# A change to a kernel

A Trainium2 kernel in raw Bass for eight cores. Each change is traced through the code before it is run; then its result is given, and at the end why.

## The inputs

From the reference program:

~~~python
kernel_name = 'mk_xattn_seq_d2_seqx_r8_12c2cf'
~~~

The reference program's inputs, by name, type and shape, before any split over the cores:

~~~text
x: float32 [8, 256, 256]
ctx_2048: float32 [8, 64, 256]
mask_BxS2_ik0: int32 [8, 64]
L0_xattn_ln1_scale: float32 [256]
L0_xattn_ln1_offset: float32 [256]
L0_xattn_wq1: float32 [256, 2048]
L0_xattn_bq1: float32 [2048]
L0_xattn_wk1: float32 [256, 2048]
L0_xattn_bk1: float32 [2048]
L0_xattn_wv1: float32 [256, 2048]
L0_xattn_bv1: float32 [2048]
L0_xattn_wo1: float32 [2048, 256]
L0_xattn_bo1: float32 [256]
L0_xattn_bias_k1: float32 [1, 1, 16, 128]
L0_xattn_bias_v1: float32 [1, 1, 16, 128]
L0_xattn_ln2_scale: float32 [256]
L0_xattn_ln2_offset: float32 [256]
L0_xattn_wq2: float32 [256, 2048]
L0_xattn_bq2: float32 [2048]
L0_xattn_wk2: float32 [256, 2048]
L0_xattn_bk2: float32 [2048]
L0_xattn_wv2: float32 [256, 2048]
L0_xattn_bv2: float32 [2048]
L0_xattn_wo2: float32 [2048, 256]
L0_xattn_bo2: float32 [256]
L0_xattn_bias_k2: float32 [1, 1, 16, 128]
L0_xattn_bias_v2: float32 [1, 1, 16, 128]
L0_xattn_ln_mlp_scale: float32 [256]
L0_xattn_ln_mlp_offset: float32 [256]
L0_xattn_w_fc1: float32 [256, 1024]
L0_xattn_b_fc1: float32 [1024]
L0_xattn_w_fc2: float32 [1024, 256]
L0_xattn_b_fc2: float32 [256]
L1_xattn_q_w: float32 [256, 256]
L1_xattn_q_b: float32 [256]
L1_xattn_kv_w: float32 [256, 512]
L1_xattn_kv_b: float32 [512]
L1_xattn_out_w: float32 [256, 256]
L1_xattn_out_b: float32 [256]
L1_xattn_postnorm_w: float32 [256]
L1_xattn_mlp_w1: float32 [256, 1024]
L1_xattn_mlp_b1: float32 [1024]
L1_xattn_mlp_w2: float32 [1024, 256]
L1_xattn_mlp_b2: float32 [256]
~~~

## The kernel

This version passes the check below. Parts that the changes do not touch are left out, as marked.

~~~python
from contextlib import ExitStack
from concourse import mybir
F32 = mybir.dt.float32
F32R = mybir.dt.float32r
BF16 = mybir.dt.bfloat16
I32 = mybir.dt.int32
ALU = mybir.AluOpType
ACT = mybir.ActivationFunctionType
AX = mybir.AxisListType
P = 128
B, Q, T, D = 8, 256, 64, 256
H, K = 16, 128
LAYERS = 2
DC = D // P
QT = Q // P
T1 = T + 1
GH = 4
NG = H // GH
G = LAYERS * NG
GW = GH * DC * P
KINDS = ("k", "v", "q", "o")
SLOTS = 4
GC = GH * T1
PAIRS = GH // 2
F = 4 * D
FC = F // P
H1, DH = 16, 16
HH = H1 // DC
PAIRS_1 = H1 // 2
PM = PAIRS_1 // DC
N1 = Q + T
LAT_1 = (0, N1 + T)
NR = Q + 2 * T
NORMS = 4
LN_EPS, RMS_EPS = 1e-5, 1e-6
MASKED = -1e30
PRODUCTS = [(0, 0), (0, 1), (1, 0)]
PAIR_ROWS = 2 * DH
ROWS = len(PRODUCTS) * PAIR_ROWS
ROW_MASK = ROWS
ROW_MAX = ROWS + 1
SINGLE = slice(ROWS, P)
KV, FOLD, LOG, VWB, TURN, AV = 0, 1, 3, 5, 6, 7
FC1, FC2 = 1, (0, 6)
CB = 5
QB, KB, VB = (7, 6), (0, 1), 4
LATB = (4, 5)
QS = (4, 6)
KS = ((2, 6), (4, 6))
MAXB, SECOND, CTXB, OUTB = 0, 4, 6, 7
TURN_MAX = (2, 3)
TURN_PV, TURN_ATTN = 2, 3
OUTB_LAST, YB, FREE = 1, (0, 7), 5
WARM_BANK = (KV, FREE)
TURNS = [("kv", 0), ("h", 0), ("kv", 1), ("kv", 2), ("p", 0), ("kv", 3), ("p", 1), ("kv", 4), ("p", 2), ("p", 3), ("kv", 5),
         ("h", 1), ("kv", 6), ("p", 4), ("p", 5), ("p", 7), ("h", 2)]
FC1_PASSES = [(0, 0), (1, 0), (0, 1)]
AHEAD, EARLY = 4, 2
LAG = 3
VALUES_BETWEEN = {5: (0, 0), 6: (0, 2), 7: (1, 0)}
VALUES_AFTER = {5: (0, 1), 7: (1, 1)}
WARM_UP = 10
WARM_NORM, WARM_TURN = (5, 8), 5
CONSTS = {}
_at = 0
for _name, _width in (("bk", LAYERS * H), ("bv", LAYERS * H), ("biask", LAYERS * H), ("biasv", LAYERS * H),
                      ("bq", LAYERS * H), ("norm", NORMS * 2 * DC), ("b1", 2 * FC), ("qb", DC), ("kb", DC), ("head", 2)):
    CONSTS[_name] = (_at, _at + _width)
    _at += _width
NCONST = _at
ROWS_BC = ("b2_0", "b2_1", "vb", "ob")
L1W = ("q", "k", "v", "o")
def build_program(nc, a, out):
    with ExitStack() as ctx:
        def sb(name, shape, dt=F32, c=ctx):
            return c.enter_context(nc.sbuf_tensor(name, shape, dt))
        sems = {}
        def sem(name):
            if name not in sems:
                sems[name] = ctx.enter_context(nc.semaphore(name))
            return sems[name]
        def wait(eng, name, value):
            if value > 0:
                eng.wait_ge(sem(name), value)
        ps = ctx.enter_context(nc.psum_tensor("ps", [P, 8, 512], F32))
        x_sb = sb("x_sb", [P, QT, D])
        ctxT = sb("ctxT", [P, DC, T])
        ident = sb("ident", [P, P])
        ones = sb("ones", [P, P])
        mhalf = sb("mhalf", [P, 1])
        consts = sb("consts", [P, NCONST])
        rows_bc = sb("rows_bc", [P, len(ROWS_BC), D])
        stats = sb("stats", [P, QT, 6])
        meanvar = sb("meanvar", [P, QT, 2])
        vareps = sb("vareps", [P, QT, 1])
        rstd = sb("rstd", [P, QT, 1])
        meansq = sb("meansq", [P, QT, 1])
        z_sb = sb("z_sb", [P, QT, D])
        hT = sb("hT", [P, DC, Q])
        hT_hi = sb("hT_hi", [P, DC, Q], F32R)
        hT_lo = sb("hT_lo", [P, DC, Q], F32R)
        ones_r = sb("ones_r", [P, P], F32R)
        warm = sb("warm", [P, 512], BF16)
        warm_act = sb("warm_act", [P, 1])
        mask_i = sb("mask_i", [P, T], I32)
        mask_f = sb("mask_f", [P, T])
        mask_g = sb("mask_g", [P, T])
        l1w = sb("l1w", [P, len(L1W), DC, D])
        mlp0 = ExitStack()
        w_hi0 = sb("w_hi0", [P, 2 * FC * D], F32R, c=mlp0)
        w_lo0 = sb("w_lo0", [P, 2 * FC * D], F32R, c=mlp0)
        mlp0.close()
        q_all = sb("q_all", [P, DC, Q])
        q_hi = sb("q_hi", [P, DC, Q], F32R)
        q_lo = sb("q_lo", [P, DC, Q], F32R)
        latT = sb("latT", [P, DC, Q])
        k_all = sb("k_all", [P, DC, Q])
        k_hi = sb("k_hi", [P, DC, NR], F32R)
        k_lo = sb("k_lo", [P, DC, NR], F32R)
        vlat = sb("vlat", [P, QT, H1, 2, DH])
        mx1 = sb("mx1", [P, QT, PAIRS_1, P - ROWS])
        attn = sb("attn", [P, DC, QT, P])
        aT = sb("aT", [P, DC, Q])
        squares = sb("squares", [P, QT, D])
        out_sb = sb("out_sb", [P, QT, D])
        ring_s = ExitStack()
        ring_0 = sb("ring_0", [P, len(KINDS), GW], c=ring_s)
        ring_s.close()
        Qst = sb("Qst", [P, PAIRS_1, Q], F32R)
        stacker = sb("stacker", [P, 4, PM, P], F32R)
        ring_1 = sb("ring_1", [P, len(KINDS), GW])
        ring_2x = ExitStack()
        ring_2 = sb("ring_2", [P, len(KINDS), GW], c=ring_2x)
        ring_3 = sb("ring_3", [P, len(KINDS), GW], c=ring_2x)
        ring_2x.close()
        w_hi1 = sb("w_hi1", [P, 2 * FC * D], F32R)
        w_lo1 = sb("w_lo1", [P, 2 * FC * D], F32R)
        ring = (ring_0, ring_1, ring_2, ring_3)
        part1 = ExitStack()
        bvd = sb("bvd", [P, LAYERS * H], c=part1)
        kT = sb("kT", [P, LAYERS * H, T1], c=part1)
        vT = sb("vT", [P, LAYERS * H, T], c=part1)
        kv_raw = sb("kv_raw", [P, 2, 2 * GH * T], c=part1)
        bqk = sb("bqk", [P, 2, GC], c=part1)
        bqk_hi = sb("bqk_hi", [P, NG, GC], F32R, c=part1)
        bqk_lo = sb("bqk_lo", [P, NG, GC], F32R, c=part1)
        WK_hi = sb("WK_hi", [P, NG, DC, GC], F32R, c=part1)
        WK_lo = sb("WK_lo", [P, NG, DC, GC], F32R, c=part1)
        VW_hi = sb("VW_hi", [P, NG, PAIRS, D], F32R, c=part1)
        VW_lo = sb("VW_lo", [P, NG, PAIRS, D], F32R, c=part1)
# ... lines 151 to 155 left out
        p_sb = sb("p_sb", [P, 2, QT, GC], c=part1)
        pn = sb("pn", [P, 2, QT, GH * T], c=part1)
        pT_hi = sb("pT_hi", [P, 2, PAIRS, Q], F32R, c=part1)
        pT_lo = sb("pT_lo", [P, 2, PAIRS, Q], F32R, c=part1)
        part1.close()
        part2 = ExitStack()
        xb = sb("xb", [P, QT, D], c=part2)
        lat = sb("lat", [P, QT, D], c=part2)
        hidden = ExitStack()
        gT = sb("gT", [P, FC, Q], c=hidden)
        gT_hi = sb("gT_hi", [P, FC, Q], F32R, c=hidden)
        gT_lo = sb("gT_lo", [P, FC, Q], F32R, c=hidden)
        hidden.close()
        plat = sb("plat", [P, 2, 2, 2 * QT + 1, Q], c=part2)
        pv_raw = sb("pv_raw", [P, NG, Q], c=part2)
        Kst = sb("Kst", [P, PAIRS_1, 2, N1], F32R, c=part2)
        single = sb("single", [P, 2, N1], c=part2)
        vctx = sb("vctx", [P, H1, 2, DH], c=part2)
        kctx = sb("kctx", [P, DC, T], c=part2)
        rsum = sb("rsum", [P, DC, QT, HH], c=part2)
        part2.close()
        block = ctx.enter_context(nc.Block())
        def out_bank(g):
            return OUTB if g < NG - 1 else OUTB_LAST
        def heads_at(e):
            return slice((1 - e) * T, (1 - e) * T + N1)
        def const(name, lo=0, hi=None):
            first, end = CONSTS[name]
            return consts[:, first + lo:(end if hi is None else first + hi)]
        def heads_of(g):
            return slice(g * GH, (g + 1) * GH)
        def wring(g, kind):
            return ring[g % SLOTS][:, KINDS.index(kind), :]
        def kv_bank(g):
            return TURN if g < G - 1 else KV
        def p_bank(g):
            return KV if g == G - 2 else TURN
        def w_of(g, kind, h, c, lo=0, hi=P):
            at = (h * DC + c) * P
            return wring(g, kind)[:, at + lo:at + hi]
        def w_in(eng, g, kind):
            eng.wait_ge(sem(f"w{kind}_in{g % SLOTS}"), 16 * (g // SLOTS + 1))
        w_full = [ring[n][:].rearrange("p k w -> p (k w)") for n in range(2)]
        w_hi = [w_hi0[:], w_hi1[:]]
        w_lo = [w_lo0[:], w_lo1[:]]
        def fc1_w(w, m, f):
            return w[:, m * F + f * P:m * F + (f + 1) * P]
        def fc2_w(w, f):
            return w[:, DC * F + f * D:DC * F + (f + 1) * D]
        W_PART = tuple(slice(i * FC * D // 2, (i + 1) * FC * D // 2) for i in range(4))
        W_HALF = (slice(0, DC * F), slice(DC * F, DC * F + FC * D))
        x_dram = a["x"].rearrange("(t p) d -> p t d", p=P)
        out_dram = out.rearrange("(t p) d -> p t d", p=P)
        def by_head(t):
            return t.rearrange("p t (h k) -> p t h k", k=T1)
        log_banks = ps[:, LOG:LOG + QT, 0:GC]
        fold_banks = ps[:, FOLD:FOLD + DC, 0:GC]
        @block.sync
        def _(sp):
            def group_loads(g, kinds):
                used = {"k": "kv_mm", "v": "kv_mm", "q": "kfold_mm", "o": "vfold_mm"}
                for kind in kinds:
                    wait(sp, used[kind], g - SLOTS + 1)
                    if kind == "o":
                        wait(sp, "bvw_done", g - SLOTS + 1)
                    sp.dma_start(wring(g, kind), a["wgroups"][g, KINDS.index(kind)]
                                 ).then_inc(sem(f"w{kind}_in{g % SLOTS}"), 16)
# ... lines 223 to 235 left out
            def mlp_loads(n):
                sp.wait_ge(sem("kfold_mm"), SLOTS + n + 1)
                sp.wait_ge(sem("bvw_done"), SLOTS + n + 1)
                sp.wait_ge(sem("vfold_mm"), SLOTS + n + 1)
                for half in range(2):
                    sp.dma_start(w_full[n][:, W_HALF[half]], a["wmlp"][n][:, W_HALF[half]]
                                 ).then_inc(sem(f"mlpw_in{n}{half}"), 16)
# ... lines 243 to 250 left out
            sp.wait_ge(sem("out_done"), 16 * QT)
        @block.gpsimd
        def _(pool):
            nc.gpsimd.memset(warm[:], 1.0).then_inc(sem("warm_done"), 1)
            nc.gpsimd.memset(ident[:], 0.0).then_inc(sem("ident_zero"), 1)
            nc.gpsimd.memset(rowc[:], 0.0).then_inc(sem("rowc_zero"), 1)
            nc.gpsimd.memset(ones_r[:].bitcast(F32), 1.0)
            nc.gpsimd.memset(mhalf[:], -0.5)
            nc.gpsimd.memset(ones[:], 1.0).then_inc(sem("pool_const"), 1)
            pool.wait_ge(sem("ident_zero"), 1)
            nc.gpsimd.affine_select(out=ident[:], in_=ident[:], compare_op=ALU.not_equal, fill=1.0, base=0,
                                    pattern=[[-1, P]], channel_multiplier=1).then_inc(sem("ident_done"), 1)
            pool.wait_ge(sem("const_in"), 16)
            nc.gpsimd.tensor_copy(kT[:, :, T], const("biask")).then_inc(sem("bias_cols"), 1)
            def root(n):
                pool.wait_ge(sem("vareps_done"), n + 1)
                nc.gpsimd.tensor_tensor(rstd[:], vareps[:], mhalf[:].unsqueeze(1).broadcast_to([P, QT, 1]), ALU.pow
                                        ).then_inc(sem("rstd_done"), 1)
            def low_weights(n, halves):
                for half in halves:
                    pool.wait_ge(sem("w_hi_done"), 4 * n + 2 * half + 2)
                    wait(pool, f"w_lo_done{n}", half)
                    nc.gpsimd.tensor_tensor(w_lo[n][:, W_HALF[half]], w_full[n][:, W_HALF[half]],
                                            w_hi[n][:, W_HALF[half]].bitcast(F32), ALU.subtract
                                            ).then_inc(sem(f"w_lo_done{n}"), 1)
            def query_bias(g):
                pool.wait_ge(sem("kT_done"), g + 1)
                pool.wait_ge(sem("bias_cols"), 1)
                wait(pool, "bqkl_done", g - 1)
                nc.gpsimd.tensor_tensor(bqk[:, g % 2].rearrange("p (h t) -> p h t", t=T1), kT[:, heads_of(g), :],
                                        const("bq", g * GH, (g + 1) * GH).unsqueeze(2).broadcast_to([P, GH, T1]), ALU.mult
                                        ).then_inc(sem("bqk_done"), 1)
                pool.wait_ge(sem("bqkh_done"), g + 1)
                nc.gpsimd.tensor_tensor(bqk_lo[:, g % NG], bqk[:, g % 2], bqk_hi[:, g % NG].bitcast(F32), ALU.subtract
                                        ).then_inc(sem("bqkl_done"), 1)
            def row_constant(g):
                w_in(pool, g, "o")
                wait(pool, "rowc_done", GH * g)
                nc.gpsimd.tensor_tensor(bvw[:], wring(g, "o").rearrange("p (h d) -> p h d", d=D),
                                        const("biasv", g * GH, (g + 1) * GH).unsqueeze(2).broadcast_to([P, GH, D]), ALU.mult
                                        ).then_inc(sem("bvw_done"), 1)
                pool.wait_ge(sem("bvw_done"), g + 1)
                for h in range(GH):
                    wait(pool, "rowc_done", GH * g + h)
                    nc.gpsimd.tensor_tensor(rowc[:, g // NG], rowc[:, g // NG], bvw[:, h], ALU.add
                                            ).then_inc(sem("rowc_done"), 1)
            pool.wait_ge(sem("pool_const"), 1)
# ... lines 298 to 308 left out
            pool.wait_ge(sem("av_mm"), G)
            pool.wait_ge(sem("rstd_done"), LAYERS + 1)
            pool.wait_ge(sem("ident_done"), 1)
            for e in range(2):
                wait(pool, "single_rows", e)
                nc.gpsimd.tensor_copy(single[SINGLE, e, :], ident[SINGLE, ROW_MAX + e:ROW_MAX + e + 1].broadcast_to([P - ROWS, N1])
                                      ).then_inc(sem("single_rows"), 1)
            pool.wait_ge(sem("mask_done"), 1)
            pool.wait_ge(sem("single_rows"), 2)
            row = slice(ROW_MASK, ROW_MASK + 1)
            nc.gpsimd.tensor_copy(single[row].rearrange("p e n -> p (e n)")[:, Q:Q + 2 * T].rearrange("p (e t) -> p e t", t=T),
                                  mask_g[row].unsqueeze(1).broadcast_to([1, 2, T])
                                  ).then_inc(sem("single_rows"), 1)
            pool.wait_ge(sem("single_rows"), 3)
            nc.gpsimd.memset(vctx[:], 0.0).then_inc(sem("vctx_ones"), 1)
            pool.wait_ge(sem("vctx_ones"), 1)
            for e in range(2):
                nc.gpsimd.memset(vctx[e * T:(e + 1) * T, e::2, 1, :], 1.0).then_inc(sem("vctx_ones"), 1)
            pool.wait_ge(sem("vctx_ones"), 3)
            pool.wait_ge(sem("w_lo_v_done"), 2)
            nc.gpsimd.memset(stacker[:].bitcast(F32), 0.0).then_inc(sem("stacker_done"), 1)
            pool.wait_ge(sem("stacker_done"), 1)
            for j, halves in enumerate(PRODUCTS):
                for side, half in enumerate(halves):
                    nc.gpsimd.tensor_copy(stacker[:, 2 * side + half, :, j * PAIR_ROWS:(j + 1) * PAIR_ROWS],
                                          ident[:].rearrange("p (i r) -> p i r", r=PAIR_ROWS)).then_inc(sem("stacker_done"), 1)
            pool.wait_ge(sem("fc2_mm"), QT)
            nc.gpsimd.memset(mx1[:], 0.0).then_inc(sem("mx_zero"), 1)
            pool.wait_ge(sem("mx_zero"), 1)
            nc.gpsimd.memset(mx1[:, :, :, 0:1], -1.0).then_inc(sem("mx_zero"), 1)
            pool.wait_ge(sem("mx_zero"), 2)
            nc.gpsimd.memset(vlat[:, :, :, 1, :], 1.0).then_inc(sem("vlat_ones"), 1)
            pool.wait_ge(sem("vlat_ones"), 1)
            for m in range(DC):
                nc.gpsimd.tensor_copy(Qst[SINGLE, m * PM:(m + 1) * PM, :].rearrange("p i q -> p (i q)"),
                                      ident[SINGLE, ROW_MASK:ROW_MASK + 1].broadcast_to([P - ROWS, PM * Q])
                                      ).then_inc(sem("q_single"), 1)
                pool.wait_ge(sem("q_single"), m + 1)
                if m == 0:
                    for full, high, low, name in ((k_all[:, 1, :], k_hi[:, 1, T:T + Q], k_lo[:, 1, T:T + Q], "k"),
                                                  (q_all[:, 1, :], q_hi[:, 1, :], q_lo[:, 1, :], "q")):
                        pool.wait_ge(sem(f"{name}_all"), DC)
                        nc.gpsimd.tensor_copy(high, full).then_inc(sem(f"{name}1_hi"), 1)
                        pool.wait_ge(sem(f"{name}1_hi"), 1)
                        nc.gpsimd.tensor_tensor(low, full, high.bitcast(F32), ALU.subtract).then_inc(sem(f"{name}1_lo"), 1)
                        pool.wait_ge(sem(f"{name}1_lo"), 1)
            low_weights(1, (0, 1))
            root(3)
        @block.tensor
        def _(pe):
            def mm(o, w, r, start=True, stop=True, **k):
                return pe.matmul(o, w, r, start=start, stop=stop, **k)
            def turn_bank_free(kind, i):
                at = TURNS.index((kind, i))
                if at:
                    before, n = TURNS[at - 1]
                    name, each = {"h": ("hT_done", DC), "kv": ("vT_done", 1), "p": ("ptl_done", 1)}[before]
                    pe.wait_ge(sem(name), each * (n + 1))
            def A(g):
                wait(pe, "kvraw_done", g)
                for n, kind in enumerate("kv"):
                    w_in(pe, g, kind)
                    w = wring(g, kind).rearrange("p (i e c k) -> p i e c k", i=PAIRS, e=2, c=DC)
                    for c in range(DC):
                        for e in range(2):
                            ins = mm(ps[T * e:T * e + T, KV, n * GH * T:(n + 1) * GH * T].rearrange("p (i k) -> p i k", k=K),
                                     ctxT[:, c, :], w[:, :, e, c, :], c == 0, c == DC - 1)
                ins.then_inc(sem("kv_mm"), 1)
            def Tkv(g):
                pe.wait_ge(sem("kvraw_done"), g + 1)
                if kv_bank(g) == TURN:
                    turn_bank_free("kv", g)
                for i in range(2 * PAIRS):
                    ins = pe.transpose(ps[:, kv_bank(g), i * P:(i + 1) * P], kv_raw[:, g % 2, i * P:(i + 1) * P], ident[:])
                ins.then_inc(sem("kvt_mm"), 1)
            def Bk(g):
                w_in(pe, g, "q")
                pe.wait_ge(sem("kT_done"), g + 1)
                wait(pe, "wkl_done", g)
                for h in range(GH):
                    for m in range(DC):
                        ins = mm(ps[:, FOLD + m, h * T1:(h + 1) * T1], w_of(g, "q", h, m), kT[:, g * GH + h, :])
                ins.then_inc(sem("kfold_mm"), 1)
            def C(g):
                w_in(pe, g, "o")
                pe.wait_ge(sem("vT_done"), g + 1)
                wait(pe, "vwl_done", g)
                for j in range(PAIRS):
                    for e in range(2):
                        h = 2 * j + e
                        ins = mm(ps[T * e:T * e + T, VWB, j * D:(j + 1) * D], vT[:, g * GH + h, :],
                                 wring(g, "o")[:, h * D:(h + 1) * D])
                ins.then_inc(sem("vfold_mm"), 1)
            def E(g):
# ... lines 403 to 406 left out
                for qt in range(QT):
                    rows = slice(qt * P, (qt + 1) * P)
                    for n, w in enumerate((WK_hi, WK_lo)):
                        for m in range(DC):
                            mm(ps[:, LOG + qt, 0:GC], hT_hi[:, m, rows], w[:, g % NG, m, :], n == 0 and m == 0, False)
                    for b in (bqk_hi, bqk_lo):
                        mm(ps[:, LOG + qt, 0:GC], ones_r[:], b[:, g % NG, :], False, False)
                    pe.wait_ge(sem("hTl_done"), DC * (g // NG + 1))
                    for m in range(DC):
                        ins = mm(ps[:, LOG + qt, 0:GC], hT_lo[:, m, rows], WK_hi[:, g % NG, m, :], False, m == DC - 1)
                ins.then_inc(sem("logit_mm"), 1)
            def Ft(g):
                pe.wait_ge(sem("pn_done"), g + 1)
                if p_bank(g) == TURN:
                    turn_bank_free("p", g)
                else:
                    pe.wait_ge(sem("vT_done"), G)
                for j in range(PAIRS):
                    for qt in range(QT):
                        ins = pe.transpose(ps[:, p_bank(g), j * Q + qt * P:j * Q + (qt + 1) * P],
                                           pn[:, g % 2, qt, j * P:(j + 1) * P], ident[:])
                ins.then_inc(sem("p_mm"), 1)
            def Gv(g):
                pe.wait_ge(sem("ptl_done"), g + 1)
                pe.wait_ge(sem("vwl_done"), g + 1)
                if g == NG:
                    pe.wait_ge(sem("z_done"), 2 * QT)
                for qt in range(QT):
                    rows = slice(qt * P, (qt + 1) * P)
                    for j in range(PAIRS):
                        for n, (p, w) in enumerate(((pT_hi, VW_hi), (pT_lo, VW_hi), (pT_hi, VW_lo))):
                            ins = mm(ps[:, AV, qt * D:(qt + 1) * D], p[:, g % 2, j, rows], w[:, g % NG, j, :],
                                     False, g % NG == NG - 1 and (j, n) == (PAIRS - 1, 2), skip_group_check=True)
                ins.then_inc(sem("av_mm"), 1)
            def X():
                pe.wait_ge(sem("x_in"), 16)
                for qt in range(QT):
                    mm(ps[:, AV, qt * D:(qt + 1) * D], ident[:], x_sb[:, qt, :], qt == 0, False, skip_group_check=True)
            def R(layer):
                pe.wait_ge(sem("rowc_done"), GH * NG * (layer + 1))
                for qt in range(QT):
                    mm(ps[:, AV, qt * D:(qt + 1) * D], ones[:], rowc[:, layer], False, False, skip_group_check=True)
            def turn_norm(n):
                if n < NORMS - 1:
                    turn_bank_free("h", n)
                else:
                    pe.wait_ge(sem("pctx_done"), PAIRS_1)
                for qt in range(QT):
                    pe.wait_ge(sem("z_done"), QT * n + qt + 1)
                    for m in range(DC):
                        ins = pe.transpose(ps[:, TURN, m * Q + qt * P:m * Q + (qt + 1) * P], z_sb[:, qt, m * P:(m + 1) * P],
                                           ident[:])
                ins.then_inc(sem("h_mm"), 1)
            def keep_warm(count, bank):
                for _ in range(count):
                    mm(ps[:, bank, :], warm[:, 0:P], warm[:])
            pe.wait_ge(sem("warm_done"), 1)
            keep_warm(WARM_UP, LOG)
# ... lines 465 to 478 left out
            def mlp(n):
# ... lines 480 to 482 left out
                def fc1(f, m, passes):
# ... lines 484 to 492 left out
                    for w, h in passes:
                        ins = mm(ps[:, FC1 + f % 4, 0:Q], fc1_w((w_hi, w_lo)[w][n], m, f), (hT_hi, hT_lo)[h][:, m, :],
                                 m == 0 and (w, h) == FC1_PASSES[0], m == DC - 1 and (w, h) == FC1_PASSES[-1])
                    if m == DC - 1 and (w, h) == FC1_PASSES[-1]:
                        ins.then_inc(sem("fc1_mm"), 1)
                def fc2(f):
# ... lines 499 to 505 left out
                    for qt in range(QT):
                        rows = slice(qt * P, (qt + 1) * P)
                        for j, (g, w) in enumerate(((gT_hi, w_hi), (gT_lo, w_hi), (gT_hi, w_lo))):
                            ins = mm(ps[:, FC2[qt], 0:D], g[:, f, rows], fc2_w(w[n], f), f == 0 and j == 0,
                                     f == FC - 1 and j == 2)
                        if f == FC - 1:
# ... lines 512 to 523 left out
            def context():
                pe.wait_ge(sem("l1w_in"), 16)
                pe.wait_ge(sem("vwl_done"), G)
                for m in range(DC):
                    for c in range(DC):
                        mm(ps[:, CB, m * T:(m + 1) * T], kw[:, c, m * P:(m + 1) * P], ctxT[:, c, :], c == 0, c == DC - 1)
                for e in range(2):
                    for c in range(DC):
                        ins = mm(ps[e * T:(e + 1) * T, CB, DC * T:DC * T + D], ctxT[:, c, :], vw[:, c, :], c == 0, c == DC - 1)
                ins.then_inc(sem("vc_mm"), 1)
            context()
# ... lines 535 to 537 left out
            for u in range(QT):
                pe.wait_ge(sem("lat_done"), u + 1)
                for m in range(DC):
                    ins = pe.transpose(ps[:, LATB[m], u * P:(u + 1) * P], lat[:, u, m * P:(m + 1) * P], ident[:])
                    if u == QT - 1:
                        ins.then_inc(sem("lat_t_mm"), 1)
            pe.wait_ge(sem("latT_done"), DC)
            for m in range(DC):
                for bank, w, made in ((KB[m], kw, "kk_mm"), (QB[m], qw, "q_mm")):
                    for c in range(DC):
                        ins = mm(ps[:, bank, 0:Q], w[:, c, m * P:(m + 1) * P], latT[:, c, :], c == 0, c == DC - 1)
                    ins.then_inc(sem(made), 1)
            def stack_q(m):
                pe.wait_ge(sem(f"q{m}_lo"), 1)
                if m:
                    pe.wait_ge(sem("kst_a_done"), 2)
                for i in range(PM):
                    for n, part in enumerate((q_hi, q_lo)):
                        ins = mm(ps[:, QS[m] + i // 2, (i % 2) * Q:(i % 2 + 1) * Q], stacker[:, n, i, :], part[:, m, :], n == 0, n == 1)
                    if i % 2:
                        ins.then_inc(sem("qs_mm"), 1)
            def stack_k(m, half):
                pe.wait_ge(sem(f"k{m}_lo"), 1)
                pe.wait_ge(sem("kc_lo"), DC)
                pe.wait_ge(sem("stacker_done"), 1 + 2 * len(PRODUCTS))
                if m == 0:
                    wait(pe, "q_all", DC * half)
                else:
                    pe.wait_ge(sem("qst_done"), 2 * (1 + half))
                    pe.wait_ge(sem("vl_done"), 1)
                for b in range(2):
                    for n, part in enumerate((k_hi, k_lo)):
                        ins = mm(ps[:, KS[m][half] + b, 0:NR], stacker[:, 2 + n, 2 * half + b, :], part[:, m, :], n == 0, n == 1)
                ins.then_inc(sem("ks_mm"), 1)
            stack_k(0, 0); stack_q(0); stack_k(0, 1)
            def latent_values(u):
                if u == 0:
                    pe.wait_ge(sem("qst_done"), 1)
                for c in range(DC):
                    ins = mm(ps[:, VB, u * D:(u + 1) * D], latT[:, c, u * P:(u + 1) * P], vw[:, c, :], c == 0, c == DC - 1)
                if u == QT - 1:
                    ins.then_inc(sem("vl_mm"), 1)
            def first(n):
                i, qt = divmod(n, QT)
                if n == 0:
                    pe.wait_ge(sem("kconst_done"), PAIRS_1)
                    pe.wait_ge(sem("q_single"), 1)
                    pe.wait_ge(sem("qst_done"), 1)
                    pe.wait_ge(sem("k_all"), DC)
                if n in (0, QT):
                    pe.wait_ge(sem("kst_d_done"), 2 * i + 2)
                if n == 2 * QT:
                    pe.wait_ge(sem("qst_done"), 2)
                    pe.wait_ge(sem("kst_a_done"), 2)
                if n == QT * PM:
                    pe.wait_ge(sem("q_single"), DC)
                    pe.wait_ge(sem("qst_done"), 2 * DC)
                    pe.wait_ge(sem("kst_a_done"), 6)
                wait(pe, "mx_done", n - 1)
                for e in range(2):
                    ins = mm(ps[:, MAXB + 2 * (n % 2) + e, 0:N1], Qst[:, i, qt * P:(qt + 1) * P], Kst[:, i, e, :])
                ins.then_inc(sem("max_mm"), 1)
            def turn_max(i):
                pe.wait_ge(sem("mx_done"), QT * (i + 1))
                for qt in range(QT):
                    ins = mm(ps[SINGLE, TURN_MAX[qt], N1:N1 + P], mx1[:, qt, i, :], ident[:])
                ins.then_inc(sem("mxt_mm"), 1)
            def second(i):
                pe.wait_ge(sem("qmax_done"), i + 1)
                if i == 0:
                    pe.wait_ge(sem("kst_a_done"), 6)
                keys = Kst[:, i].rearrange("p e n -> p (e n)")
                for e in range(2):
                    if i:
                        pe.wait_ge(sem("plat_done"), 2 * i - 1 + e)
                    for c in range(QT):
                        ins = mm(ps[:, SECOND + e, c * Q:(c + 1) * Q], keys[:, LAT_1[e] + c * P:LAT_1[e] + (c + 1) * P], Qst[:, i, :])
                    ins.then_inc(sem("lat_mm"), 1)
                wait(pe, "pctx_done", i)
                mm(ps[:, CTXB, 0:Q], keys[:, Q:Q + 2 * T], Qst[:, i, :]).then_inc(sem("ctxp_mm"), 1)
            def values(g, blocks=range(QT + 1), heads=range(GH)):
                if blocks[0] == 0:
                    pe.wait_ge(sem("plat_done"), 2 * (2 * g + heads[-1] // 2 + 1))
                    pe.wait_ge(sem("pctx_done"), 2 * g + heads[-1] // 2 + 1)
                    if out_bank(g) == OUTB:
                        wait(pe, "raw_done", g)
                    if g == 0:
                        pe.wait_ge(sem("vl_done"), 1)
                        pe.wait_ge(sem("vc_done"), 2)
                for c in blocks:
                    for i in heads:
                        s, e = divmod(i, 2)
                        v = vlat[:, c, GH * g + i] if c < QT else vctx[:, GH * g + i]
                        p = plat[:, g % 2, s, 2 * e + c if c < QT else 2 * QT, :]
                        ins = mm(ps[32 * i:32 * i + 32, out_bank(g), 0:Q], v.rearrange("p r d -> p (r d)"), p, c == 0, c == QT)
                if blocks[-1] == QT and heads[-1] == GH - 1:
                    ins.then_inc(sem("o_mm"), 1)
            def turn_values(m):
                pe.wait_ge(sem("raw_done"), 2 * m + 2)
                pe.wait_ge(sem("qmax_done"), PAIRS_1)
                wait(pe, "attn_done", m)
                for u in range(QT):
                    for g in range(2):
                        ins = pe.transpose(ps[:, TURN_PV, u * D + g * P:u * D + (g + 1) * P],
                                           pv_raw[:, 2 * m + g, u * P:(u + 1) * P], ident[:])
                ins.then_inc(sem("pv_turned"), 1)
            def turn_attn(m):
                pe.wait_ge(sem("attn_done"), m + 1)
                wait(pe, "aT_done", m)
                for u in range(QT):
                    ins = pe.transpose(ps[:, TURN_ATTN, u * P:(u + 1) * P], attn[:, m, u, :], ident[:])
                ins.then_inc(sem("attn_turned"), 1)
            first(0); latent_values(0)
            pe.wait_ge(sem("kst_d_done"), 4)
            first(1); latent_values(1)
            first(2); stack_q(1); turn_max(0); first(3)
            stack_k(1, 0); stack_k(1, 1)
            for i in range(2, PAIRS_1):
                first(2 * i)
                if i > LAG:
                    second(i - LAG)
                if i in VALUES_BETWEEN:
                    group, part = VALUES_BETWEEN[i]
                    values(group, (part,))
                turn_max(i - 1); first(2 * i + 1)
                if i == LAG:
                    second(0)
                if i in VALUES_AFTER:
                    group, part = VALUES_AFTER[i]
                    values(group, (part,))
            second(PAIRS_1 - 3)
            turn_max(PAIRS_1 - 1)
            values(1, (2,))
            second(PAIRS_1 - 2)
            values(2, (0,))
            turn_values(0)
            second(PAIRS_1 - 1)
            values(2, (1, 2))
            def residual_rows(u):
                pe.wait_ge(sem("xb_done"), 2)
                if u == 0:
                    pe.wait_ge(sem("mx_done"), QT * PAIRS_1)
                else:
                    pe.wait_ge(sem("raw_done"), NG - 1)
                mm(ps[:, YB[u], 0:D], ident[:], xb[:, u, :], True, False)
            def out_rows(c):
                pe.wait_ge(sem("aT_done"), c + 1)
                for u in range(QT):
                    ins = mm(ps[:, YB[u], 0:D], aT[:, c, u * P:(u + 1) * P], ow[:, c, :], False, c == DC - 1)
                    if c == DC - 1:
                        ins.then_inc(sem("y_mm"), 1)
            values(NG - 1, heads=(0, 1))
            turn_attn(0)
            values(NG - 1, heads=(2, 3))
            residual_rows(0)
            turn_values(1)
            residual_rows(1)
            out_rows(0)
            turn_attn(1)
            out_rows(1)
            mlp(1)
        @block.scalar
        def _(act):
            A_ = nc.scalar.activation
            def wk_hi(g):
                act.wait_ge(sem("kfold_mm"), g + 1)
                wait(act, "logit_mm", g - NG + 1)
                A_(WK_hi[:, g % NG], fold_banks, ACT.Copy).then_inc(sem("wkh_done"), 1)
            def kv_out(g):
                act.wait_ge(sem("kv_mm"), g + 1)
                wait(act, "kvt_mm", g - 1)
                A_(kv_raw[:, g % 2], ps[:, KV, :], ACT.Copy).then_inc(sem("kvraw_done"), 1)
            def bqk_high(g):
                act.wait_ge(sem("bqk_done"), g + 1)
                wait(act, "logit_mm", g - NG + 1)
                A_(bqk_hi[:, g % NG], bqk[:, g % 2], ACT.Copy).then_inc(sem("bqkh_done"), 1)
            def vw_hi(g):
                act.wait_ge(sem("vfold_mm"), g + 1)
                wait(act, "av_mm", g - NG + 1)
                A_(VW_hi[:, g % NG].rearrange("p j d -> p (j d)"), ps[:, VWB, :], ACT.Copy).then_inc(sem("vwh_done"), 1)
            def exp(g):
                act.wait_ge(sem("sub_done"), g + 1)
                A_(p_sb[:, g % 2], p_sb[:, g % 2], ACT.Exp, scale=float(K) ** -0.5).then_inc(sem("exp_done"), 1)
            def pt_hi(g):
                act.wait_ge(sem("p_mm"), g + 1)
                wait(act, "av_mm", g - 1)
                A_(pT_hi[:, g % 2].rearrange("p j q -> p (j q)"), ps[:, p_bank(g), :], ACT.Copy).then_inc(sem("pth_done"), 1)
            def turned_norm(n):
                act.wait_ge(sem("h_mm"), n + 1)
                first = CONSTS["norm"][0] + n * 2 * DC
                for m in range(DC):
                    ins = A_(hT[:, m, :], ps[:, TURN, m * Q:(m + 1) * Q], ACT.Identity,
                             scale=consts[:, first + m:first + m + 1], bias=consts[:, first + DC + m:first + DC + m + 1])
                    ins.then_inc(sem("hT_done"), 1)
            def w_high(n, part):
                act.wait_ge(sem(f"mlpw_in{n}{part // 2}"), 16)
                A_(w_hi[n][:, W_PART[part]], w_full[n][:, W_PART[part]], ACT.Copy).then_inc(sem("w_hi_done"), 1)
            act.wait_ge(sem("pool_const"), 1)
            A_(warm_act[:], ones[:, 0:1], ACT.Exp)
# ... lines 737 to 746 left out
            act.wait_ge(sem("bvw_done"), G)
            for part in range(len(W_PART)):
                w_high(1, part)
            def mlp(n, func):
                turned_norm(LAYERS + n)
# ... lines 752 to 759 left out
                for f in range(FC):
# ... lines 761 to 763 left out
                    if n == 0:
                        act.wait_ge(sem("single_rows"), 3)
                        A_(Kst[SINGLE, f], single[SINGLE], ACT.Copy).then_inc(sem("kconst_done"), 1)
            act.wait_ge(sem("av_mm"), G)
            act.wait_ge(sem("vareps_done"), LAYERS + 1)
# ... lines 769 to 776 left out
            def q_stacked(m):
                for b in range(2):
                    act.wait_ge(sem("qs_mm"), 2 * m + b + 1)
                    A_(Qst[0:ROWS, m * PM + 2 * b:m * PM + 2 * b + 2, :].rearrange("p i q -> p (i q)"), ps[0:ROWS, QS[m] + b, :], ACT.Copy
                       ).then_inc(sem("qst_done"), 1)
            def k_stacked(m, half):
                act.wait_ge(sem("ks_mm"), 2 * m + half + 1)
                for e in range(2):
                    A_(Kst[0:ROWS, m * PM + 2 * half:m * PM + 2 * half + 2, e, :], ps[0:ROWS, KS[m][half]:KS[m][half] + 2, heads_at(e)], ACT.Copy,
                       scale=const("head", e, e + 1)[0:ROWS]).then_inc(sem("kst_a_done"), 1)
            q_stacked(0); k_stacked(0, 1)
            A_(warm_act[:], ones[:, 0:1], ACT.Exp)
            q_stacked(1); k_stacked(1, 0); k_stacked(1, 1)
            def exps(i):
                g, s = divmod(i, 2)
                wait(act, "o_mm", g - 1)
                for e in range(2):
                    act.wait_ge(sem("lat_mm"), 2 * i + e + 1)
                    A_(plat[:, g % 2, s, e * QT:(e + 1) * QT, :].rearrange("p c q -> p (c q)"), ps[:, SECOND + e, :], ACT.Exp,
                       scale=1.0 / DH).then_inc(sem("plat_done"), 1)
                act.wait_ge(sem("ctxp_mm"), i + 1)
                A_(plat[:, g % 2, s, 2 * QT, :], ps[:, CTXB, 0:Q], ACT.Exp, scale=1.0 / DH).then_inc(sem("pctx_done"), 1)
            def raw(g):
                act.wait_ge(sem("o_mm"), g + 1)
                A_(pv_raw[:, g, :], ps[:, out_bank(g), 0:Q], ACT.Copy).then_inc(sem("raw_done"), 1)
            def turned_attn(m):
                act.wait_ge(sem("attn_turned"), m + 1)
                A_(aT[:, m, :], ps[:, TURN_ATTN, 0:Q], ACT.Copy).then_inc(sem("aT_done"), 1)
# ... lines 805 to 819 left out
        def _(dve):
            V = nc.vector
            def kv_turned(g):
                dve.wait_ge(sem("kvt_mm"), g + 1)
                for n, (dst, bias, made) in enumerate(((kT, const("bk"), "kT_done"), (vT, bvd[:], "vT_done"))):
                    V.tensor_tensor(dst[:, heads_of(g), 0:T],
                                    ps[:, kv_bank(g), n * GH * T:(n + 1) * GH * T].rearrange("p (h t) -> p h t", t=T),
                                    bias[:, heads_of(g)].unsqueeze(2).broadcast_to([P, GH, T]), ALU.add).then_inc(sem(made), 1)
            def wk_lo(g):
                dve.wait_ge(sem("wkh_done"), g + 1)
                V.tensor_tensor(WK_lo[:, g % NG], fold_banks, WK_hi[:, g % NG].bitcast(F32), ALU.subtract
                                ).then_inc(sem("wkl_done"), 1)
            def vw_lo(g):
                dve.wait_ge(sem("vwh_done"), g + 1)
                V.tensor_tensor(VW_lo[:, g % NG].rearrange("p j d -> p (j d)"), ps[:, VWB, :],
                                VW_hi[:, g % NG].rearrange("p j d -> p (j d)").bitcast(F32), ALU.subtract
                                ).then_inc(sem("vwl_done"), 1)
            def pt_lo(g):
                dve.wait_ge(sem("pth_done"), g + 1)
                V.tensor_tensor(pT_lo[:, g % 2].rearrange("p j q -> p (j q)"), ps[:, p_bank(g), :],
                                pT_hi[:, g % 2].rearrange("p j q -> p (j q)").bitcast(F32), ALU.subtract
                                ).then_inc(sem("ptl_done"), 1)
            def maxima(g):
                dve.wait_ge(sem("logit_mm"), g + 1)
                V.tensor_reduce(mx[:, g % 2], by_head(log_banks), AX.X, ALU.max).then_inc(sem("mxl_done"), 1)
            def less_max(g):
                dve.wait_ge(sem("mxl_done"), g + 1)
                V.tensor_tensor(by_head(p_sb[:, g % 2]), by_head(log_banks),
                                mx[:, g % 2].unsqueeze(3).broadcast_to([P, QT, GH, T1]), ALU.subtract
                                ).then_inc(sem("sub_done"), 1)
            def sums(g):
                dve.wait_ge(sem("exp_done"), g + 1)
                V.tensor_reduce(sm[:, g % 2], by_head(p_sb[:, g % 2]), AX.X, ALU.add).then_inc(sem("sum_done"), 1)
                dve.wait_ge(sem("sum_done"), g + 1)
                V.reciprocal(rs[:, g % 2], sm[:, g % 2]).then_inc(sem("rs_done"), 1)
            def weights(g):
                dve.wait_ge(sem("rs_done"), g + 1)
                wait(dve, "p_mm", g - 1)
                V.tensor_tensor(pn[:, g % 2].rearrange("p t (h k) -> p t h k", k=T), by_head(p_sb[:, g % 2])[:, :, :, 0:T],
                                rs[:, g % 2].unsqueeze(3).broadcast_to([P, QT, GH, T]), ALU.mult).then_inc(sem("pn_done"), 1)
            x_sum = ps[:, AV, :].rearrange("p (t d) -> p t d", t=QT)
            norm_source = (x_sb[:], x_sum, x_sum)
            def norm_stats(n):
                if n:
                    dve.wait_ge(sem("av_mm"), NG * n)
                for qt in range(QT):
                    V.bn_stats(stats[:, qt, :], norm_source[n][:, qt, :]).then_inc(sem("stats_done"), 1)
                for qt in range(QT):
                    dve.wait_ge(sem("stats_done"), QT * n + qt + 1)
                    V.bn_aggr(meanvar[:, qt, :], stats[:, qt, :]).then_inc(sem("var_done"), 1)
                dve.wait_ge(sem("var_done"), QT * (n + 1))
                V.tensor_scalar(vareps[:], meanvar[:, :, 1:2], LN_EPS, None, ALU.add).then_inc(sem("vareps_done"), 1)
            def norm_rows(n):
                dve.wait_ge(sem("rstd_done"), n + 1)
                wait(dve, "h_mm", n)
                for qt in range(QT):
                    if n < NORMS - 1:
                        ins = V.tensor_scalar(z_sb[:, qt, :], norm_source[n][:, qt, :], meanvar[:, qt, 0:1], rstd[:, qt, :],
                                              ALU.subtract, ALU.mult)
                    else:
                        ins = V.tensor_scalar(z_sb[:, qt, :], ps[:, YB[qt], 0:D], rstd[:, qt, :], None, ALU.mult)
                    ins.then_inc(sem("z_done"), 1)
            def norm_halves(n):
                for m in range(DC):
                    dve.wait_ge(sem("hT_done"), DC * n + m + 1)
                    V.tensor_copy(hT_hi[:, m, :], hT[:, m, :]).then_inc(sem("hTh_done"), 1)
                    dve.wait_ge(sem("hTh_done"), DC * n + m + 1)
                    V.tensor_tensor(hT_lo[:, m, :], hT[:, m, :], hT_hi[:, m, :].bitcast(F32), ALU.subtract
                                    ).then_inc(sem("hTl_done"), 1)
# ... lines 889 to 912 left out
            vb3 = vb_row.rearrange("p (h d) -> p h d", d=DH)
            def low_weights(part):
                dve.wait_ge(sem("w_hi_done"), part + 1)
                V.tensor_tensor(w_lo[0][:, W_PART[part]], w_full[0][:, W_PART[part]], w_hi[0][:, W_PART[part]].bitcast(F32),
                                ALU.subtract).then_inc(sem("w_lo_v_done"), 1)
            def mlp(n, src, dst, made):
# ... lines 919 to 947 left out
            dve.wait_ge(sem("lat_t_mm"), 2)
            V.tensor_copy(latT[:, 1, :], ps[:, LATB[1], 0:Q]).then_inc(sem("latT_done"), 1)
            def halves(full, high, low, name, count):
                V.tensor_copy(high, full).then_inc(sem(f"{name}_hi"), 1)
                dve.wait_ge(sem(f"{name}_hi"), count)
                V.tensor_tensor(low, full, high.bitcast(F32), ALU.subtract).then_inc(sem(f"{name}_lo"), 1)
            dve.wait_ge(sem("kctx_done"), 1)
            for m in range(DC):
                both = [part[:, m, :].rearrange("p (a t) -> p a t", t=T)[:, 0::NR // T - 1] for part in (k_hi, k_lo)]
                halves(kctx[:, m, :].unsqueeze(1).broadcast_to([P, 2, T]), *both, "kc", m + 1)
            dve.wait_ge(sem("k_all"), 1)
            halves(k_all[:, 0, :], k_hi[:, 0, T:T + Q], k_lo[:, 0, T:T + Q], "k0", 1)
            dve.wait_ge(sem("q_all"), 1)
            halves(q_all[:, 0, :], q_hi[:, 0, :], q_lo[:, 0, :], "q0", 1)
            dve.wait_ge(sem("ks_mm"), 1)
            for i in range(2):
                for e in range(2):
                    V.tensor_scalar(Kst[0:ROWS, i, e, :], ps[0:ROWS, KS[0][0] + i, heads_at(e)], const("head", e, e + 1)[0:ROWS], None,
                                    ALU.mult).then_inc(sem("kst_d_done"), 1)
            def latent_values():
                dve.wait_ge(sem("vl_mm"), 1)
                dve.wait_ge(sem("vlat_ones"), 1)
                for u in range(QT):
                    ins = V.tensor_tensor(vlat[:, u, :, 0, :], ps[:, VB, u * D:(u + 1) * D].rearrange("p (h d) -> p h d", d=DH),
                                          vb3, ALU.add)
                ins.then_inc(sem("vl_done"), 1)
            def maximum(n):
                i, qt = divmod(n, QT)
                dve.wait_ge(sem("max_mm"), n + 1)
                V.tensor_reduce(mx1[:, qt, i, 1:3], ps[:, MAXB + 2 * (n % 2):MAXB + 2 * (n % 2) + 2, 0:N1], AX.X, ALU.max
                                ).then_inc(sem("mx_done"), 1)
            def max_rows(i):
                dve.wait_ge(sem("mxt_mm"), i + 1)
                dve.wait_ge(sem("q_single"), i // PM + 1)
                if i < PAIRS_1 - 1:
                    dve.wait_ge(sem("max_mm"), QT * (i + 2))
                V.tensor_scalar(Qst[SINGLE, i, :].rearrange("p (t q) -> p t q", t=QT), ps[SINGLE, TURN_MAX[0]:TURN_MAX[1] + 1, N1:N1 + P],
                                -1.0, None, ALU.mult).then_inc(sem("qmax_done"), 1)
            dve.wait_ge(sem("mx_zero"), 2)
            maximum(0); maximum(1); latent_values()
            for i in range(1, PAIRS_1):
                maximum(2 * i); max_rows(i - 1); maximum(2 * i + 1)
            max_rows(PAIRS_1 - 1)
            dve.wait_ge(sem("lat_done"), QT)
            V.tensor_tensor(xb[:], lat[:], ob_row.unsqueeze(1).broadcast_to([P, QT, D]), ALU.add).then_inc(sem("xb_done"), 1)
            for m in range(DC):
                dve.wait_ge(sem("pv_turned"), m + 1)
                heads = ps[:, TURN_PV, :].rearrange("p (u h r) -> p u h r", u=QT, r=2 * DH)
                V.reciprocal(rsum[:, m], heads[:, :, :, DH]).then_inc(sem("rsum_done"), 1)
                dve.wait_ge(sem("rsum_done"), m + 1)
                V.tensor_tensor(attn[:, m].rearrange("p u (h d) -> p u h d", d=DH), heads[:, :, :, 0:DH],
                                rsum[:, m].unsqueeze(3).broadcast_to([P, QT, HH, DH]), ALU.mult).then_inc(sem("attn_done"), 1)
            dve.wait_ge(sem("square_done"), QT)
            V.tensor_scalar(vareps[:], meansq[:], RMS_EPS, None, ALU.add).then_inc(sem("vareps_done"), 1)
            mlp(1, lat[:], out_sb, "out_made")
def kernel(**inputs):
    import numpy as np
    import concourse.bacc as bacc
    from concourse.bass_utils import run_bass_kernel_spmd
    v = {k: np.asarray(x) for k, x in inputs.items()}
    l0, l1 = "L0_xattn_", "L1_xattn_"
    def cols(w):
        return w.reshape(-1, P).T
    groups = []
    for n in range(LAYERS):
        wq, wk, wv, wo = (v[f"{l0}w{c}{n + 1}"] for c in "qkvo")
# ... lines 1014 to 1043 left out
    aps = {k: nc.dram_tensor(f"in_{k}", x.shape, mybir.dt.from_np(x.dtype), kind="ExternalInput").ap()
           for k, x in in_maps[0].items()}
    out = nc.dram_tensor("out_0", (Q, D), F32, kind="ExternalOutput").ap()
    build_program(nc, aps, out)
    r = run_bass_kernel_spmd(nc, [{f"in_{k}": x for k, x in m.items()} for m in in_maps], core_ids=list(range(B)))
    return np.stack([r.results[b]["out_0"] for b in range(B)])
~~~

## The check

Each version is built for the chip and then run in the instruction-level simulator with its race detector on. The run must end, and the outputs must be finite and agree with the reference within bounds. A version can fail by a data race, a semaphore race, a deadlock, NaN or inf, wrong values, a read of memory that it has not written, or a refusal by the build. The simulator fills memory that was never written with NaN and refuses most reads of bytes that still belong to an earlier tile. The race detector takes semaphore waits and drains, with what follows from them, as order. Queue order serves between TensorE's matmuls and transposes, except in the row-tile case below; on another engine it does not order a compute instruction's write after an earlier compute instruction's read, whatever the distance. It also counts as data races, when nothing orders them, two engines on one PSUM bank and 32-partition quadrant, reads included; two matmuls from different row tiles of one tiling mode into one bank and quadrant; and two Pool instructions in which different Q7 cores both read or both write the same 16 partitions, the cores being counted from each operand's start partition. A wait on an engine's compute instruction covers its earlier compute instructions. Most reads of SBUF or PSUM bytes last written under another tensor's name are refused, padding included.

## Change 1, to the kernel above

~~~diff
--- before.py
+++ after.py
@@ -56,9 +56,10 @@
          ("h", 1), ("kv", 6), ("p", 4), ("p", 5), ("p", 7), ("h", 2)]
 FC1_PASSES = [(0, 0), (1, 0), (0, 1)]
 AHEAD, EARLY = 4, 2
-LAG = 3
-VALUES_BETWEEN = {5: (0, 0), 6: (0, 2), 7: (1, 0)}
-VALUES_AFTER = {5: (0, 1), 7: (1, 1)}
+EARLY_TURNS = 2
+SECOND_BEFORE = {3: 1, 4: 2, 5: 3}
+SECOND_AFTER = {2: 0, 5: 4, 6: 5, 7: 6}
+VALUES = {4: (0, (0,)), 5: (0, (1, 2)), 6: (1, (0, 1)), 7: (1, (2,))}
 WARM_UP = 10
 WARM_NORM, WARM_TURN = (5, 8), 5
 CONSTS = {}
@@ -118,7 +119,7 @@
         k_hi = sb("k_hi", [P, DC, NR], F32R)
         k_lo = sb("k_lo", [P, DC, NR], F32R)
         vlat = sb("vlat", [P, QT, H1, 2, DH])
-        mx1 = sb("mx1", [P, QT, PAIRS_1, P - ROWS])
+        mx1 = sb("mx1", [P, ROWS + QT * PAIRS_1 * (P - ROWS)])
         attn = sb("attn", [P, DC, QT, P])
         aT = sb("aT", [P, DC, Q])
         squares = sb("squares", [P, QT, D])
@@ -182,6 +183,11 @@
         def const(name, lo=0, hi=None):
             first, end = CONSTS[name]
             return consts[:, first + lo:(end if hi is None else first + hi)]
+        def max_turned(i):
+            if i < EARLY_TURNS:
+                return ps[:, TURN_MAX[0]:TURN_MAX[1] + 1, N1:N1 + P]
+            return ps[:, CTXB, Q:2 * Q].rearrange("p (t q) -> p t q", t=QT)
+        max_slots = mx1[:, ROWS:].rearrange("p (n r) -> p n r", r=P - ROWS)
         def heads_of(g):
             return slice(g * GH, (g + 1) * GH)
         def wring(g, kind):
@@ -335,7 +341,7 @@
             pool.wait_ge(sem("fc2_mm"), QT)
             nc.gpsimd.memset(mx1[:], 0.0).then_inc(sem("mx_zero"), 1)
             pool.wait_ge(sem("mx_zero"), 1)
-            nc.gpsimd.memset(mx1[:, :, :, 0:1], -1.0).then_inc(sem("mx_zero"), 1)
+            nc.gpsimd.memset(max_slots[:, :, 0:1], -1.0).then_inc(sem("mx_zero"), 1)
             pool.wait_ge(sem("mx_zero"), 2)
             nc.gpsimd.memset(vlat[:, :, :, 1, :], 1.0).then_inc(sem("vlat_ones"), 1)
             pool.wait_ge(sem("vlat_ones"), 1)
@@ -599,8 +605,12 @@
                 ins.then_inc(sem("max_mm"), 1)
             def turn_max(i):
                 pe.wait_ge(sem("mx_done"), QT * (i + 1))
+                if i >= EARLY_TURNS:
+                    pe.wait_ge(sem("qmax_done"), i)
+                    pe.wait_ge(sem("kst_a_done"), 6)
                 for qt in range(QT):
-                    ins = mm(ps[SINGLE, TURN_MAX[qt], N1:N1 + P], mx1[:, qt, i, :], ident[:])
+                    n = QT * i + qt
+                    ins = pe.transpose(max_turned(i)[:, qt, :], mx1[:, n * (P - ROWS):n * (P - ROWS) + P], ident[:])
                 ins.then_inc(sem("mxt_mm"), 1)
             def second(i):
                 pe.wait_ge(sem("qmax_done"), i + 1)
@@ -652,27 +662,22 @@
             first(1); latent_values(1)
             first(2); stack_q(1); turn_max(0); first(3)
             stack_k(1, 0); stack_k(1, 1)
+            first(4)
             for i in range(2, PAIRS_1):
-                first(2 * i)
-                if i > LAG:
-                    second(i - LAG)
-                if i in VALUES_BETWEEN:
-                    group, part = VALUES_BETWEEN[i]
-                    values(group, (part,))
                 turn_max(i - 1); first(2 * i + 1)
-                if i == LAG:
-                    second(0)
-                if i in VALUES_AFTER:
-                    group, part = VALUES_AFTER[i]
-                    values(group, (part,))
-            second(PAIRS_1 - 3)
+                if i in SECOND_BEFORE:
+                    second(SECOND_BEFORE[i])
+                if i in VALUES:
+                    values(*VALUES[i])
+                if i < PAIRS_1 - 1:
+                    first(2 * i + 2)
+                if i in SECOND_AFTER:
+                    second(SECOND_AFTER[i])
             turn_max(PAIRS_1 - 1)
-            values(1, (2,))
-            second(PAIRS_1 - 2)
             values(2, (0,))
-            turn_values(0)
             second(PAIRS_1 - 1)
             values(2, (1, 2))
+            turn_values(0)
             def residual_rows(u):
                 pe.wait_ge(sem("xb_done"), 2)
                 if u == 0:
@@ -974,14 +979,14 @@
             def maximum(n):
                 i, qt = divmod(n, QT)
                 dve.wait_ge(sem("max_mm"), n + 1)
-                V.tensor_reduce(mx1[:, qt, i, 1:3], ps[:, MAXB + 2 * (n % 2):MAXB + 2 * (n % 2) + 2, 0:N1], AX.X, ALU.max
+                V.tensor_reduce(max_slots[:, n, 1:3], ps[:, MAXB + 2 * (n % 2):MAXB + 2 * (n % 2) + 2, 0:N1], AX.X, ALU.max
                                 ).then_inc(sem("mx_done"), 1)
             def max_rows(i):
                 dve.wait_ge(sem("mxt_mm"), i + 1)
                 dve.wait_ge(sem("q_single"), i // PM + 1)
-                if i < PAIRS_1 - 1:
+                if i < EARLY_TURNS:
                     dve.wait_ge(sem("max_mm"), QT * (i + 2))
-                V.tensor_scalar(Qst[SINGLE, i, :].rearrange("p (t q) -> p t q", t=QT), ps[SINGLE, TURN_MAX[0]:TURN_MAX[1] + 1, N1:N1 + P],
+                V.tensor_scalar(Qst[SINGLE, i, :].rearrange("p (t q) -> p t q", t=QT), max_turned(i)[SINGLE],
                                 -1.0, None, ALU.mult).then_inc(sem("qmax_done"), 1)
             dve.wait_ge(sem("mx_zero"), 2)
             maximum(0); maximum(1); latent_values()
~~~

### Trace

1. The hunks in order.
   - Constants: `LAG`, `VALUES_BETWEEN` and `VALUES_AFTER` go; `EARLY_TURNS = 2`, `SECOND_BEFORE`, `SECOND_AFTER` and `VALUES` come.
   - `mx1` becomes flat, `ROWS + QT * PAIRS_1 * (P - ROWS)` wide.
   - Helpers `max_turned(i)` (banks 2 and 3, or bank 6 columns 256:512) and `max_slots`.
   - Pool: the -1.0 memset goes through `max_slots`.
   - `turn_max`: new waits for i >= 2, and a 128-row transpose replaces the 32-row matmul.
   - PE loop: `first`, `second`, `values` and `turn_values(0)` are reordered.
   - DVE: `maximum` writes `max_slots`; in `max_rows` the `max_mm` wait is kept only for i < 2, and the source is `max_turned(i)`.

2. Shapes. `ROWS` is 3*32 = 96, so a slot is 32 columns and `mx1` is 96 + 16*32 = 608 floats against 512 before. That is 384 bytes more per partition, which is small. Slot n starts at column 96 + 32n. The transpose reads columns 32n to 32n+127, so its output rows 96 to 127 are slot n. For n = 0 rows 0 to 95 are the padding; for n = 5 they are slots 2 to 4; for n = 15 the read ends at column 608 exactly. In bounds.

3. Who writes those bytes? `memset(mx1[:], 0.0)` covers all 608 columns, the -1.0 memset waits for `mx_zero` 1, and DVE waits for `mx_zero` 2 before `maximum(0)`. PE waits for `mx_done` QT*(i+1), which follows both. Does a later `maximum` overwrite what a transpose reads? `maximum(n+1)` writes slot n+1, outside the window ending at slot n. For qt = 0 the window ends at slot 2i, and slot 2i+1 lies beyond it. Closed. The values are finite, input, identity and output are all F32, and the output is [128, 128]. The rows that `max_rows` reads hold -1, the two maxima and zeros as before.

4. Early turns, i = 0 and 1. The transpose now writes all four quadrants of banks 2 and 3, columns 320:448. Other users around these turns are `stack_k(0, 0)`, whose DVE readers finish before PE passes `kst_d_done` 4, and the odd `first(n)`. `turn_max(0)` waits for `mx_done` 2, so `maximum(1)` has read. `max_rows(0)` waits for `max_mm` 4, so `first(3)` is complete, and `first(5)` waits for `mx_done` 4, which `maximum(3)` gives after `max_rows(0)`. `max_rows(1)` waits for `max_mm` 6 (`first(5)`), and `first(7)` waits for `mx_done` 6, that is `maximum(5)`, after `max_rows(1)`. Closed by these counts.

5. Late turns use bank 6. Its earlier users are `stack_q(1)` (banks 6, 7) and `stack_k(1, 1)` (banks 6, 7), the latter read by ACT. `pe.wait_ge(sem("kst_a_done"), 6)` covers them, since the sixth increment is the last of `k_stacked(1, 1)` and `q_stacked(1)` comes earlier on ACT. Closed for those.

6. `second(i)` also uses bank 6: `mm(ps[:, CTXB, 0:Q], ...)` increments `ctxp_mm`, and `exps(i)` on ACT reads `ps[:, CTXB, 0:Q]` and increments `pctx_done`. The new PE order by hand:
   - i = 2: `turn_max(1)`, `first(5)`, `first(6)`, `second(0)`.
   - i = 3: `turn_max(2)`, `first(7)`, `second(1)`, `first(8)`.
   - i = 5: `turn_max(4)`, `first(11)`, `second(3)`, `values(0, (1, 2))`, `first(12)`, `second(4)`.
   - i = 7: `turn_max(6)`, `first(15)`, `values(1, (2,))`, `second(6)`; then `turn_max(7)`.

7. Is the ACT read in `exps(0)` ordered with the transposes of `turn_max(2)`? The transposes write bank 6, columns 256:512, on all partitions; the ACT read takes bank 6, columns 0:256, on all partitions. The columns differ, but the Trainium skill's PSUM page states that a different address in the same bank and quadrant still collides. `turn_max(2)` waits for `mx_done` 6, `qmax_done` 2 and `kst_a_done` 6.
   - `mx_done` 6 comes from `maximum(5)`, which needs `max_mm` 6, that is `first(5)`, issued before `second(0)`.
   - `qmax_done` 2 comes from `max_rows(1)`: `mxt_mm` 2, `q_single` 1, `max_mm` 6. No ACT read of `CTXB` is behind it.
   - `kst_a_done` 6 comes from ACT before `exps(0)`.
   
   `second(0)` itself only starts the read, and `pctx_done` 1 is first awaited by PE in `second(1)`, after `turn_max(2)`. `exps(0)` is after `ctxp_mm` 1 but has no edge to or from the transposes. They are unordered: PE write against ACT read, one bank, all quadrants.

8. Do DVE reads of bank 6 fare better? `max_rows(2)` reads partitions 96:128 after `mxt_mm` 3. PE then issues `first(7)` and `second(1)`. `second(1)` waits for `qmax_done` 2, `plat_done` 1 and 2, and `pctx_done` 1, then writes bank 6. `max_rows(2)` is what makes `qmax_done` 3, so that count does not cover it. `first(7)` needs `mx_done` 6, also earlier than `max_rows(2)` on DVE. This is a second unordered pair, PE write against DVE read in quadrant 3. `exps(0)` against `max_rows(2)` is a third, a read against a read, which the check counts too. The same shape returns at `turn_max(4)` after `second(2)`.

9. Could the left-out ACT lines close step 7? They fix where `exps` and `raw` stand on ACT. `exps(0)` cannot precede `ctxp_mm` 1, and the printed waits of `turn_max(2)` cannot be met by any ACT increment after it: `kst_a_done` has 2 increments from each of three printed `k_stacked` calls, six in all, before the exps. So they do not.

10. Deadlock. `turn_max(2)` needs `max_rows(1)`, which needs `first(5)`, already issued. `turn_max(7)` needs `qmax_done` 7, whose transpose was issued at i = 7. `values(0, (0,))` needs `plat_done` 4 and `pctx_done` 2, from `second(1)`. `exps(4)` needs `o_mm` 1, given before `second(4)`, and `exps(6)` needs `o_mm` 2, given by `values(1, (2,))` before `second(6)`. `turn_values(0)` needs `raw_done` 2 and `qmax_done` 8, both reachable. The order of `raw` on ACT is left out and is not judged; no printed cycle appears.

11. Values. The bank 6 columns hold complete results before each reader by `mxt_mm` and `ctxp_mm`, and the next transpose waits for `qmax_done` i. The flags cleared by a transpose hurt no open group: `CTXB` takes one complete matmul, and the groups of `values` are in bank 7, or in bank 1 for the last group. So the bytes would come out right if no collision occurred.

12. Weighing. Layout, bounds, counts and byte ordering hold. The certain fault is that sharing bank 6 brings no wait on `pctx_done` before `turn_max(2)` and no guard between `max_rows(2)` and `second(1)`. It rests on missing semaphore edges, so it exists on every schedule and is met first at `turn_max(2)`. The forecast is a data race in the form of a PSUM bank conflict.

Verdict before the run: it fails with a data race (chance of passing: 6 in 100).

### Result

The version failed with a data race.

~~~text
PsumBankConflict: PSUM bank conflict (core 0): Activation READ(ps) and the earlier PE WRITE(ps) both use PSUM bank 6, partitions 0-31, and nothing orders them: the earlier instruction is PE instruction #663 and engine Activation is only synchronized with PE instructions through #661.
Prior Instruction I-1286 :  PE Matmult out=[dt.float32@ps_set+3456:[[4096, 128], [1, 128]]] in=[dt.float32@ident_set:[[128, 128], [1, 128]], dt.float32@mx1_set+160:[[608, 128], [1, 128]]] start_tensor_calc=True stop_tensor_calc=True is_transpose=True tile_size=(128, 128) tile_position=(0, 0)  update:S[mxt_mm]++1
Current Instruction I-1875 : ACT Activation wait:S[ctxp_mm]>=1 out=[dt.float32@plat_set+1024:[[5120, 128], [1, 256]]] in=[dt.float32@ps_set+3072:[[4096, 128], [1, 256]], 0, 0.0625, 0] func=ActivationFunctionType.Exp  update:S[pctx_done]++1
~~~

## Trying a fix

Step 7 found it: `ps_set+3456` and `mx1_set+160` are slot 5 of `turn_max(2)`, and the read at `ps_set+3072` behind `ctxp_mm` 1 is `exps(0)`. Step 8's second unordered pair, `max_rows(2)` against `second(1)`, needs the reverse guard. Both sharers of bank 6 must await each other's readers.

~~~diff
--- before.py
+++ after.py
@@ -604,4 +604,5 @@
                     ins = mm(ps[:, MAXB + 2 * (n % 2) + e, 0:N1], Qst[:, i, qt * P:(qt + 1) * P], Kst[:, i, e, :])
                 ins.then_inc(sem("max_mm"), 1)
+            turned, seconds = [], []
             def turn_max(i):
                 pe.wait_ge(sem("mx_done"), QT * (i + 1))
@@ -609,8 +610,10 @@
                     pe.wait_ge(sem("qmax_done"), i)
                     pe.wait_ge(sem("kst_a_done"), 6)
+                    wait(pe, "pctx_done", len(seconds))
                 for qt in range(QT):
                     n = QT * i + qt
                     ins = pe.transpose(max_turned(i)[:, qt, :], mx1[:, n * (P - ROWS):n * (P - ROWS) + P], ident[:])
                 ins.then_inc(sem("mxt_mm"), 1)
+                turned.append(i)
             def second(i):
                 pe.wait_ge(sem("qmax_done"), i + 1)
@@ -625,4 +628,6 @@
                     ins.then_inc(sem("lat_mm"), 1)
                 wait(pe, "pctx_done", i)
+                pe.wait_ge(sem("qmax_done"), len(turned))
+                seconds.append(i)
                 mm(ps[:, CTXB, 0:Q], keys[:, Q:Q + 2 * T], Qst[:, i, :]).then_inc(sem("ctxp_mm"), 1)
             def values(g, blocks=range(QT + 1), heads=range(GH)):
~~~

The late turns now wait for `pctx_done` 1, 2, 3, 5, 6, 7, and the context matmuls of `second(1)` to `second(7)` for `qmax_done` 3, 4, 5, 5, 6, 7, 8, so every use of bank 6 follows the last read. Each count's producers are already issued on PE, `first(2 * i + 2)` included. The risk is a deadlock if the left-out ACT order puts `raw(1)` before `exps(5)`, which is unlikely. Chance of passing: 88 in 100.

The patched version passed the check.

The pass confirms that the waits on `pctx_done` and `qmax_done` order bank 6 without a deadlock, so the guessed ACT order did no harm; the patched version was not run on a chip. The patch cures the fault and keeps the turns in bank 6. It gives up the overlap of late transposes with context exps. The wait for `qmax_done` 2 in `second(0)` is more order than bank 6 needs. Neither wait was tested alone.

## Why change 1 failed

The deciding rule is in the check and on the Trainium skill's PSUM page: two engines may not access one bank and quadrant unordered, even at different columns. Before the change the turned maxima went to banks 2 and 3, which `exps` never reads, and the `max_mm` wait in `max_rows(i)` kept the next write of those banks before its read.

A chip would be harmed whenever the two overlap: that page measures a collision error and mostly wrong reads.

The trace in hindsight. The forecast was right, by the real cause. Step 7 decided it: it named the reported pair and showed that each of the three waits leaves out `pctx_done` 1. Step 9 rightly kept the left-out ACT calls from mattering.

Step 5 omits earlier users of bank 6, among them `stack_k(0, 1)`, also on banks 6 and 7, and the query projection into `QB[1]`. Its `kst_a_done` 6 covers the first, and the `q_all` wait in `stack_k(0, 1)` stands between the second and everything later on bank 6.

The two further pairs of step 8, `max_rows(2)` against `second(1)` and against `exps(0)`, follow from the code but were not reported. The patched version orders both: the context matmul of `second(1)` waits for `qmax_done` 3, and `turn_max(2)` waits for `pctx_done` 1. Its pass also agrees with steps 2, 3 and 10 on the flat `mx1` and the new PE order, which it keeps.

To carry over. When a change moves a PE result into unused columns of a PSUM bank that another engine reads, list every reader and writer of that bank and quadrant and find the wait, or the chain of waits, that orders each pair on two different engines, because disjoint columns do not separate them.
